# A change to a kernel

A Trainium2 kernel in Tile for eight cores. Each change is traced through the code before it is run; then its result is given, and at the end why.

## The inputs

From the reference program:

~~~python
kernel_name = 'mk_seq_preln_d1_jaxref_r8_388b5b'
_drawn_inputs = setup_float32
def setup_float32(seed: int=0):
    np.random.seed(seed)
    _w = jnp.asarray
    def _L0_attn_setup():
        import jax, jax.numpy as jnp
        import numpy as np
        B, T, D = (4, 512, 128)
        def _rmsnorm(y, w):
            return y * jax.lax.rsqrt(jnp.mean(y * y, axis=-1, keepdims=True) + 1e-06) * w
        key = jax.random.key(0)
        ks = jax.random.split(key, 6)
        std = np.sqrt(2.0 / D).astype(np.float32)
        return {'x': jax.random.normal(ks[0], (B, T, D), dtype=jnp.float32), 'Wr': jax.random.normal(ks[1], (D, D), dtype=jnp.float32) * std, 'Wk': jax.random.normal(ks[2], (D, D), dtype=jnp.float32) * std, 'Wv': jax.random.normal(ks[3], (D, D), dtype=jnp.float32) * std, 'Wo': jax.random.normal(ks[4], (D, D), dtype=jnp.float32) * std, 'decay': jnp.ones((D,), dtype=jnp.float32) * 0.99, 'ln_w': jnp.ones((D,), dtype=jnp.float32)}
    _L0_attn_in = _L0_attn_setup()
    def _L0_ffn_setup():
        import jax, jax.numpy as jnp
        import numpy as np
        NUM_EXPERTS = 8
        IN_FEATURES = 128
        HIDDEN_FEATURES = 512
        GATE_DIM = 16
        EPS = 0.0001
        key = jax.random.key(0)
        ks = jax.random.split(key, 7)
        hidden_states = jax.random.normal(ks[0], (1, 256, IN_FEATURES), dtype=jnp.float32)
        wg_red = jax.random.normal(ks[1], (GATE_DIM, IN_FEATURES), dtype=jnp.float32) * 0.02
        wg = jax.random.normal(ks[2], (NUM_EXPERTS, GATE_DIM), dtype=jnp.float32)
        w1 = jax.random.uniform(ks[3], (NUM_EXPERTS, IN_FEATURES, HIDDEN_FEATURES), dtype=jnp.float32)
        b1 = jax.random.uniform(ks[4], (NUM_EXPERTS, HIDDEN_FEATURES), dtype=jnp.float32)
        w2 = jax.random.uniform(ks[5], (NUM_EXPERTS, HIDDEN_FEATURES, IN_FEATURES), dtype=jnp.float32)
        b2 = jax.random.uniform(ks[6], (NUM_EXPERTS, IN_FEATURES), dtype=jnp.float32)
        return {'hidden_states': hidden_states, 'wg_red': wg_red, 'wg': wg, 'w1': w1, 'b1': b1, 'w2': w2, 'b2': b2}
    _L0_ffn_in = _L0_ffn_setup()
    _d = {'L0_attn_x': _L0_attn_in['x'], 'L0_attn_Wr': _L0_attn_in['Wr'], 'L0_attn_Wk': _L0_attn_in['Wk'], 'L0_attn_Wv': _L0_attn_in['Wv'], 'L0_attn_Wo': _L0_attn_in['Wo'], 'L0_attn_decay': _L0_attn_in['decay'], 'L0_attn_ln_w': _L0_attn_in['ln_w'], 'L0_ffn_wg_red': _L0_ffn_in['wg_red'], 'L0_ffn_wg': _L0_ffn_in['wg'], 'L0_ffn_w1': _L0_ffn_in['w1'], 'L0_ffn_b1': _L0_ffn_in['b1'], 'L0_ffn_w2': _L0_ffn_in['w2'], 'L0_ffn_b2': _L0_ffn_in['b2']}
    _x0 = _d['L0_attn_x']
    _d['L0_attn_x'] = jax.random.normal(jax.random.fold_in(jax.random.key(0), 1), (4, 1024, 128), dtype=_x0.dtype)
    del _x0
    return _d
def setup_float32(seed=0):
    import zlib
    import numpy as np
    out = dict(_drawn_inputs(seed))
    spreads = {'L0_attn_decay': (0.9900000095367432, 0.2), 'L0_attn_ln_w': (1.0, 0.6)}
    factors = {'L0_ffn_b1': 8.0, 'L0_ffn_b2': 8.0}
    for name, (base, spread) in spreads.items():
        noise = np.random.default_rng([zlib.crc32(name.encode()), seed]).standard_normal(out[name].shape)
        drawn = base * np.exp(spread * noise) if base else spread * noise
        out[name] = jnp.asarray(drawn.astype(out[name].dtype))
    for name, factor in factors.items():
        out[name] = (out[name] * factor).astype(out[name].dtype)
    return out
def setup_inputs():
    return {k: jnp.asarray(v).astype(jnp.bfloat16) for k, v in setup_float32(0).items()}
~~~

## The kernel

This version passes the check below. Lines that stand in the diff are not repeated here, as marked.

~~~python
import numpy as np
from concourse import bass, mybir
F32 = mybir.dt.float32
F16 = mybir.dt.float16
BF16 = mybir.dt.bfloat16
I32 = mybir.dt.int32
ALU = mybir.AluOpType
ACT = mybir.ActivationFunctionType
AX = mybir.AxisListType
ENG = mybir.EngineType
def input_shard_spec():
    return {"L0_attn_x": (("core_a", "core_b"), "hbm", None)}
def kernel(tc, ins, outs):
    nc = tc.nc
    out = outs[0]
    V, S, T, G = nc.vector, nc.scalar, nc.tensor, nc.gpsimd
    LNEXP, EXPTANH, GELU = "natural_log_exp_and_others", "exp_and_others", "gelu_and_others"
    with tc.sbuf_pool(name="sb", bufs=1) as sb, tc.psum_pool(name="ps", bufs=1) as ps:
        def tile(shape, dt, name):
            return sb.tile(shape, dt, name=name)
        B = ps.tile([128, 8, 512], F32, name="B")
        BH = B[:].bitcast(BF16)
        x = tile([128, 4, 128], BF16, "x")
        W = {n: tile([128, 128], BF16, n) for n in ("Wk", "Wv", "Wr", "Wo")}
        dl = tile([128, 2], BF16, "dl")
        wgT = tile([16, 8], BF16, "wgT")
        wgr = tile([16, 128], BF16, "wgr")
        b1r = tile([128, 128], BF16, "b1r")
        b2s = tile([8, 128], BF16, "b2s")
        w1 = tile([128, 8, 512], BF16, "w1")
        w2 = tile([128, 8, 4, 128], BF16, "w2")
        nc.sync.dma_start(out=x[:], in_=ins["L0_attn_x"][:, :, :].flatten().rearrange("(p i d) -> p i d", p=128, i=4))
        nc.scalar.dma_start(out=W["Wk"][:], in_=ins["L0_attn_Wk"][:, :])
        nc.sync.dma_start(out=dl[:, 0:1], in_=ins["L0_attn_decay"][:].rearrange("(p o) -> p o", o=1))
        nc.scalar.dma_start(out=W["Wv"][:], in_=ins["L0_attn_Wv"][:, :])
        nc.sync.dma_start(out=wgT[:], in_=ins["L0_ffn_wg"][:, :].rearrange("e g -> g e"))
        nc.sync.dma_start(out=wgr[:], in_=ins["L0_ffn_wg_red"][:, :])
        nc.sync.dma_start(out=W["Wr"][:], in_=ins["L0_attn_Wr"][:, :])
        nc.sync.dma_start(out=W["Wo"][:], in_=ins["L0_attn_Wo"][:, :])
        nc.sync.dma_start(out=dl[:, 1:2], in_=ins["L0_attn_ln_w"][:].rearrange("(p o) -> p o", o=1))
        for g in range(4):
            nc.sync.dma_start(out=b1r[32 * g : 32 * g + 32, :], in_=ins["L0_ffn_b1"][:, :].rearrange("e (c p) -> (e c) p", p=128))
        nc.sync.dma_start(out=b2s[:], in_=ins["L0_ffn_b2"][:, :])
        for h in range(2):
            es = slice(4 * h, 4 * h + 4)
            nc.sync.dma_start(out=w1[:, es, :], in_=ins["L0_ffn_w1"][es, :, :].rearrange("e d h -> d e h"))
# ... lines 47 to 60 stand in the diff
        V.memset(crall[:, 17:72:18], 512.0)
# ... lines 62 to 85 stand in the diff
            V.bn_stats(st1[:, i, :], x[:, i, :])
# ... lines 87 to 148 stand in the diff
            kv[:].rearrange("d p i -> d (p i)"), 0.0, ALU.mult, ALU.add,
        )
# ... lines 151 to 201 stand in the diff
        carry = tile([128, 1], F32, "carry")
        V.tensor_tensor(junk[:], every[:], crt[:, 0:8], ALU.mult)
        V.tensor_reduce(carry[:], junk[:], AX.X, ALU.add)
# ... lines 205 to 243 stand in the diff
            S.activation(ysq[:, 2 * hh : 2 * hh + 2, :], y[:, 2 * hh : 2 * hh + 2, :], ACT.Square)
        for i in range(4):
            T.matmul(ms_ps[:, i : i + 1], lhsT=ysq[:, i, :], rhs=onec[:], start=True, stop=True)
        ov = B[:, 2:4, 0:274].rearrange("p b (i n) -> p b i n", i=2)
        for i in range(4):
            o_i = ov[:, i // 2, i % 2, :]
            T.matmul(o_i[:, 128:137], lhsT=y[:, i, :], rhs=rhsO[:, 128:137], start=True, stop=False)
            T.matmul(o_i[:, 128:137], lhsT=y[:, i, :], rhs=rhsO[:, 137:146], start=False, stop=True)
            T.matmul(o_i[:, 0:128], lhsT=y[:, i, :], rhs=rhsO[:, 0:128], start=True, stop=True)
        rs = tile([128, 4], F32, "rs")
        rsqrt(rs[:], ms_ps, eps[:, 1:2], "rms")
        HB = (0, 1, 4, 5)
# ... lines 256 to 262 stand in the diff
        x2c = tile([128, 4, 128], F32, "x2c")
        def x2c_(i):
            V.scalar_tensor_tensor(x2c[:, i, :], ov[:, i // 2, i % 2, 0:128], rs[:, i : i + 1], xc[:, i, :], ALU.mult, ALU.add)
        lg = tile([128, 4, 8], F32, "lg")
        V.tensor_tensor(lg[:], lg9[:, :, 0:8], xg[:], ALU.add)
        x2c_(0)
        mx = tile([128, 4], F32, "mx")
        V.tensor_reduce(mx[:], lg[:], AX.X, ALU.max)
        mxb = mx[:].unsqueeze(2).to_broadcast([128, 4, 8])
        x2c_(1)
        oh0 = tile([128, 4, 8], F32, "oh0")
        V.tensor_tensor(oh0[:], lg[:], mxb, ALU.is_equal)
        x2c_(2)
        oh1 = tile([128, 4, 8], F32, "oh1")
        V.tensor_tensor(oh1[:], oh0[:], prio[:], ALU.mult)
        x2c_(3)
        pm = tile([128, 4], F32, "pm")
        V.tensor_reduce(pm[:], oh1[:], AX.X, ALU.max)
        oh = tile([128, 4, 8], BF16, "oh")
        V.tensor_tensor(oh[:], oh1[:], pm[:].unsqueeze(2).to_broadcast([128, 4, 8]), ALU.is_equal)
        rk_ps = B[:, 6, 64:96].rearrange("p (i e) -> p i e", i=4)
        T.matmul(rk_ps, lhsT=ones8[:], rhs=eC[:], start=True, stop=False)
        T.matmul(rk_ps, lhsT=U8[:], rhs=oh[:], start=False, stop=False)
        T.matmul(
            rk_ps.rearrange("p (h j) e -> p h j e", h=2)[:, :, 1, :], lhsT=ones8[:],
            rhs=oh[:].rearrange("p (h j) e -> p h j e", h=2)[:, :, 0, :], start=False, stop=True,
        )
        ss2 = tile([128, 4], F32, "ss2")
        sq2 = tile([128, 128], BF16, "sq2")
        for i in range(4):
            S.activation(sq2[:], x2c[:, i, :], ACT.Square, accum_out=ss2[:, i : i + 1])
        rstd2 = tile([128, 4], F32, "rstd2")
        rsqrt(rstd2[:], ss2[:], eps[:, 0:1], "2", scale=1.0 / 128.0)
# ... lines 296 to 306 stand in the diff
        pe = tile([128, 4, 8], F32, "pe")
        V.tensor_tensor(pe[:], rk_ps, oh[:], ALU.mult)
        pos = tile([128, 4], F32, "pos")
        V.tensor_reduce(pos[:], pe[:], AX.X, ALU.add)
        ovmf = tile([128, 4], F32, "ovmf")
        V.tensor_scalar(ovmp[:, 4:8], pos[:], 512.0, None, ALU.is_ge)
        P = tile([128, 4, 512], BF16, "P")
        for i in range(4):
            V.tensor_scalar(P[:, i, :], io512[:], pos[:, i : i + 1], None, ALU.is_equal)
            if i == 1:
                ovr_ps = B[:, 6, 96:101]
                T.matmul(ovr_ps, lhsT=U8[:], rhs=ovmp[:, 4:9], start=True, stop=False)
                for k in range(1, 5):
                    T.matmul(ovr_ps, lhsT=ones8[:], rhs=ovmp[:, 4 - k : 9 - k], start=False, stop=k == 4)
                ovr = tile([128, 5], F32, "ovr")
                V.tensor_copy(ovr[:], ovr_ps)
                ovf = tile([128, 1], I32, "ovf")
# ... lines 324 to 345 stand in the diff
        xsv = tile([128, 32], BF16, "xsv")
        XB = (7, 6)
        def gather(h):
            for j in range(2):
                T.matmul(B[:, XB[h], :], lhsT=xn2[:, 2 * h + j, :], rhs=P[:, 2 * h + j, :], start=j == 0, stop=j == 1)
        gather(0)
# ... lines 352 to 369 stand in the diff
        PT = tile([128, 4, 512], BF16, "PT")
        PTv = tile([128, 2, 512], BF16, "PTv")
        hV = [tile([128, 4, 4, 32], BF16, f"hV{g}") for g in range(2)]
        pr = tile([128, 512], F16, "pr")
        allr = tile([128, 8, 512], BF16, "allr")
        def w1c(e, c):
            return w1[:, e, 128 * c : 128 * c + 128]
        def up(h, g):
            hp = B[:, HB[g], :].rearrange("p (e c s) -> p e c s", e=2, c=4)
            for q in range(2):
                e = 2 * g + q
                for c in range(4):
                    T.matmul(hp[:, q, c, :], lhsT=w1c(e, c), rhs=xsT[:, h, 64 * e : 64 * e + 64], start=False, stop=q == 1 and c == 3)
            S.activation(hT[h][g][:], hp, ACT.Gelu)
# ... lines 384 to 390 stand in the diff
            V.tensor_copy(osb[:, h, g, :], B[:, OB[h], cs])
        UB = ((6, 0), (2, 0))
        def back(h):
            b, o_ = UB[h]
            for j in range(2):
                i = 2 * h + j
                u = B[:, b, o_ + 128 * j : o_ + 128 * j + 128]
                for g in range(2):
                    T.matmul(u, lhsT=PTv[:, g, 128 * i : 128 * i + 128], rhs=osv[:, g, :], start=g == 0, stop=False)
                for g in range(4):
                    T.matmul(u, lhsT=PT[:, g, 128 * i : 128 * i + 128], rhs=osb[:, h, g, :], start=False, stop=g == 3)
            for j in range(2):
                i = 2 * h + j
                u = B[:, b, o_ + 128 * j : o_ + 128 * j + 128]
                V.scalar_tensor_tensor(fin[:, i, :], u, score[:, i : i + 1], x2[:, i, :], ALU.mult, ALU.add)
        def send(h):
            with tc.collective(replica_groups=[list(range(8))], shared_outs=[allr[:]], sems=1) as cc:
                (recv,) = cc.sems
                fs = slice(256 * h, 256 * h + 256)
                inc = cc.remote_dma_broadcast_einops(allr[:, :, fs], fin[:, 2 * h : 2 * h + 2, :].rearrange("p i d -> p (i d)"), remote_sem=recv, repeat="R p f -> S p R f")
                cc.wait_inc(recv, inc, acquire=[allr[:, :, fs]])
            nc.sync.dma_start(out=out[:, :, :].flatten().rearrange("(r p f) -> p r f", r=8, p=128)[:, :, fs], in_=allr[:, :, fs])
# ... lines 413 to 422 stand in the diff
                    for c in range(4):
                        T.matmul(hp[:, q, c, :], lhsT=w1c(4 * g + q, c), rhs=xsv[:], start=False, stop=q == 3 and c == 3)
                S.activation(hV[g][:], hp, ACT.Gelu)
            for g in range(4):
                V.tensor_scalar(PT[:, g, :], pr[:], slot[:, g : g + 1], None, ALU.is_equal)
            for g in range(2):
                V.tensor_scalar(PTv[:, g, :], pr[:], slotv[:, g : g + 1], None, ALU.is_equal)
            for g in range(4):
                down(0, g)
# ... lines 432 to 438 stand in the diff
                V.tensor_copy(osv[:, g, :], B[:, 6, cs])
            for g in range(4):
                up(1, g)
            back(0)
        with cmp.Else():
            for i in range(4):
                T.transpose(BH[:, 6, 128 * i : 128 * i + 128], xn2[:, i, :], ident[:])
            xn2T = tile([128, 512], BF16, "xn2T")
            V.tensor_copy(xn2T[:], BH[:, 6, 0:512])
            wt = tile([128, 4, 8], F32, "wt")
            V.tensor_tensor(wt[:], oh[:], score[:].unsqueeze(2).to_broadcast([128, 4, 8]), ALU.mult)
            acc = tile([128, 4, 128], F32, "acc")
            V.tensor_copy(acc[:], x2[:])
            for e in range(8):
                hD = tile([128, 4, 512], BF16, f"hD{e % 2}") if e < 2 else hDs[e % 2]
                hDs = [hD, None] if e == 0 else [hDs[0], hD] if e == 1 else hDs
                for c in range(4):
                    h_p = B[:, HB[c], :]
                    T.matmul(h_p, lhsT=b1r[0:32, :], rhs=ident[0:32, 4 * e + c : 4 * e + c + 1].to_broadcast([32, 512]), start=True, stop=False)
                    T.matmul(h_p, lhsT=w1c(e, c), rhs=xn2T[:], start=False, stop=True)
                    S.activation(hD[:, c, :], h_p, ACT.Gelu)
                oe = B[:, 2 + e % 2, :].rearrange("p (i d) -> p i d", i=4)
                for i in range(4):
                    T.matmul(oe[:, i, :], lhsT=ident[0:8, e : e + 1].to_broadcast([8, 128]), rhs=b2s[:], start=True, stop=False)
                    for c in range(4):
                        T.matmul(oe[:, i, :], lhsT=hD[:, c, i * 128 : (i + 1) * 128], rhs=w2[:, e, c, :], start=False, stop=c == 3)
                for i in range(4):
                    dst = fin if e == 7 else acc
                    V.scalar_tensor_tensor(dst[:, i, :], oe[:, i, :], wt[:, i, e : e + 1], acc[:, i, :], ALU.mult, ALU.add)
        send(0)
        with tc.If(flag == 0, preferred_fallthrough_block=True):
            for g in range(4):
                down(1, g)
            back(1)
        send(1)
        sched.__exit__(None, None, None)
~~~

## The check

Each version is built for the chip and then run in the instruction-level simulator with its race detector on. The run must end, and the outputs must be finite and agree with the reference within bounds. A version can fail by a data race, a semaphore race, a deadlock, NaN or inf, wrong values, a read of memory that it has not written, or a refusal by the build. The simulator fills memory that was never written with NaN and refuses most reads of bytes that still belong to an earlier tile. Tile gives a tile its slot at its first write; tiles of one tag take their slots in the order in which the code first writes them, while other ready work may be reordered; a deadlock over slots is found when the kernel is built.

## Change 1, to the kernel above

~~~diff
--- before.py
+++ after.py
@@ -47,14 +47,32 @@
         for h in range(2):
             es = slice(4 * h, 4 * h + 4)
             nc.sync.dma_start(out=w2[:, es, :, :], in_=ins["L0_ffn_w2"][es, :, :].rearrange("e (c p) d -> p e c d", p=128))
-        sched = tc.manual_schedule(engines={ENG.Activation, ENG.DVE, ENG.PE})
+        sched = tc.manual_schedule(engines={ENG.Activation, ENG.DVE, ENG.PE, ENG.Pool})
         sched.__enter__()
         S.preload_act_table_set(LNEXP)
         ident = tile([128, 128], BF16, "ident")
         V.memset(ident[:], 0.0)
+        ones8 = tile([128, 128], BF16, "ones8")
+        V.memset(ones8[:], 8.0)
         G.affine_select(out=ident[:], in_=ident[:], compare_op=ALU.not_equal, fill=1.0, base=0, pattern=[[-1, 128]], channel_multiplier=1)
         tcol = tile([128, 512], F32, "tcol")
         G.iota(tcol[:], pattern=[[1, 4], [4, 128]], base=0, channel_multiplier=0, allow_small_or_imprecise_dtypes=True)
+        U8 = tile([128, 128], BF16, "U8")
+        G.affine_select(out=U8[:], in_=ones8[:], compare_op=ALU.is_gt, fill=0.0, base=0, pattern=[[1, 128]], channel_multiplier=-1)
+        prio = tile([128, 4, 8], F32, "prio")
+        G.iota(prio[:], pattern=[[0, 4], [-1, 8]], base=8, channel_multiplier=0, allow_small_or_imprecise_dtypes=True)
+        eC = tile([128, 4, 8], BF16, "eC")
+        G.iota(eC[:], pattern=[[0, 4], [1, 8]], base=0, channel_multiplier=0, allow_small_or_imprecise_dtypes=True)
+        io512 = tile([128, 512], F16, "io512")
+        G.iota(io512[:], pattern=[[1, 8], [8, 64]], base=0, channel_multiplier=0, allow_small_or_imprecise_dtypes=True)
+        iov = tile([128, 32], F16, "iov")
+        G.iota(iov[:], pattern=[[8, 32]], base=0, channel_multiplier=0, allow_small_or_imprecise_dtypes=True)
+        slot = tile([128, 4], F32, "slot")
+        for q in range(2):
+            G.iota(slot[64 * q : 64 * q + 64, :], pattern=[[2, 4]], base=q, channel_multiplier=8, allow_small_or_imprecise_dtypes=True)
+        slotv = tile([128, 2], F32, "slotv")
+        for q in range(4):
+            G.iota(slotv[32 * q : 32 * q + 32, :], pattern=[[4, 2]], base=512 + q, channel_multiplier=8, allow_small_or_imprecise_dtypes=True)
         crall = tile([128, 72], F32, "crall")
         V.memset(crall[:], 0.0)
         V.memset(crall[:, 9:72:20], 1.0)
@@ -62,24 +80,24 @@
         crt = tile([128, 9], F32, "crt")
         pid = V.partition_id()
         V.tensor_copy(crt[:].unsqueeze(1), crall[:].rearrange("p (r f) -> p r f", r=8)[:, bass.ds(pid, 1), :])
-        ones = tile([128, 128], BF16, "ones")
-        V.memset(ones[:], 1.0)
-        ones8 = tile([128, 128], BF16, "ones8")
-        V.memset(ones8[:], 8.0)
         eps = tile([128, 3], F32, "eps")
         V.memset(eps[:, 0:1], 1e-5)
         V.memset(eps[:, 1:2], 4e-6)
         V.memset(eps[:, 2:3], 1.0)
+        warm = tile([128, 512], BF16, "warm")
+        V.memset(warm[:], 0.0)
+        o16 = tile([16, 128], F32, "o16")
+        V.memset(o16[:], 1.0)
         onec = tile([128, 1], BF16, "onec")
         V.memset(onec[:], 1.0 / 128.0)
         avg = tile([128, 128], F32, "avg")
         V.memset(avg[:], 1.0 / 128.0)
-        o16 = tile([16, 128], F32, "o16")
-        V.memset(o16[:], 1.0)
         g3 = tile([128, 25], BF16, "g3")
         V.memset(g3[:, 24:25], 1.0 / 128.0)
         ovmp = tile([128, 12], BF16, "ovmp")
         V.memset(ovmp[:], 0.0)
+        ones = tile([128, 128], BF16, "ones")
+        V.memset(ones[:], 1.0)
         st1 = tile([128, 4, 6], F32, "st1")
         mv1 = tile([128, 4, 2], F32, "mv1")
         for i in range(4):
@@ -87,62 +105,77 @@
         for i in range(4):
             V.bn_aggr(mv1[:, i, :], st1[:, i, :])
         ld = tile([128, 4], F32, "ld")
-        G.tensor_scalar(ld[:, 0:1], dl[:, 0:1], -1.0, 40.0, ALU.mult, ALU.min)
-        S.activation(ld[:, 1:2], ld[:, 0:1], ACT.Exp)
-        S.activation(ld[:, 2:3], ld[:, 1:2], ACT.Ln, bias=eps[:, 2:3])
-        G.tensor_scalar(ld[:, 3:4], ld[:, 2:3], -1.0, float(np.log(np.float32(1e-7))), ALU.mult, ALU.max)
-        lgd = ld[:, 3:4]
-        sc = tile([128, 2], F32, "sc")
-        G.tensor_scalar(sc[:, 1:2], lgd, crt[:, 8:9], float(np.log(1e10)), ALU.mult, ALU.add)
+        V.tensor_scalar(ld[:, 0:1], dl[:, 0:1], -1.0, 40.0, ALU.mult, ALU.min)
         def rsqrt(out_ap, in_ap, bias, nm, scale=1.0):
             t = tile(list(out_ap.shape), F32, "ln_" + nm)
             S.activation(t[:], in_ap, ACT.Ln, bias=bias, scale=scale)
             S.activation(out_ap, t[:], ACT.Exp, scale=-0.5)
         rstd1 = tile([128, 4], F32, "rstd1")
         rsqrt(rstd1[:], mv1[:, :, 1], eps[:, 0:1], "1")
+        S.activation(ld[:, 1:2], ld[:, 0:1], ACT.Exp)
+        S.activation(ld[:, 2:3], ld[:, 1:2], ACT.Ln, bias=eps[:, 2:3])
+        xn_ps = BH[:, 1, 0:512].rearrange("p (i f) -> p i f", i=4)
+        xr_ps = BH[:, 1, 512:1024].rearrange("p (i f) -> p i f", i=4)
         wT_ps = BH[:, 0, 0:512].rearrange("p (j f) -> p j f", j=4)
-        for j, n in enumerate(("Wk", "Wv", "Wr", "Wo")):
-            T.transpose(wT_ps[:, j, :], W[n][:], ident[:])
+        def warm_up(n):
+            for _ in range(n):
+                T.matmul(B[:, 7, :], lhsT=warm[:, 0:128], rhs=warm[:], start=True, stop=True)
+        for i in range(4):
+            T.transpose(xr_ps[:, i, :], x[:, i, :], ident[:])
+        T.transpose(wT_ps[:, 0, :], W["Wk"][:], ident[:])
+        T.transpose(wT_ps[:, 1, :], W["Wv"][:], ident[:])
         wT = tile([128, 3, 128], BF16, "wT")
+        xn = tile([128, 4, 128], BF16, "xn")
+        for i in range(4):
+            V.tensor_scalar(xn[:, i, :], x[:, i, :], mv1[:, i, 0:1], rstd1[:, i : i + 1], ALU.subtract, ALU.mult)
+            T.transpose(xn_ps[:, i, :], xn[:, i, :], ident[:])
+        lgd = ld[:, 3:4]
+        sc = tile([128, 2], F32, "sc")
+        V.tensor_scalar(lgd, ld[:, 2:3], -1.0, float(np.log(np.float32(1e-7))), ALU.mult, ALU.max)
+        V.tensor_scalar(sc[:, 1:2], lgd, crt[:, 8:9], float(np.log(1e10)), ALU.mult, ALU.add)
+        g10 = tile([128, 512], F32, "g10")
+        S.activation(g10[:], tcol[:], ACT.Exp, bias=sc[:, 1:2], scale=lgd)
+        S.activation(sc[:, 0:1], lgd, ACT.Exp)
+        V.tensor_copy(wT[:, 0:2, :], wT_ps[:, 0:2, :])
         wg2 = tile([16, 8], F32, "wg2")
-        G.tensor_tensor(wg2[:], wgT[:], wgT[:], ALU.mult)
+        V.tensor_tensor(wg2[:], wgT[:], wgT[:], ALU.mult)
         T.matmul(B[:, 5, 0:8], lhsT=o16[:], rhs=wg2[:], start=True, stop=True)
         T.matmul(B[:, 5, 8:16], lhsT=wgr[:], rhs=wgT[:], start=True, stop=True)
+        xnT = tile([128, 4, 128], BF16, "xnT")
+        V.tensor_copy(xnT[:], xn_ps)
         gi = tile([128, 8], F32, "gi")
+        gi2 = tile([128, 8], F32, "gi2")
         V.tensor_scalar(gi[:], B[:, 5, 0:8], 1e-8, None, ALU.max)
-        gi2 = tile([128, 8], F32, "gi2")
-        xn = tile([128, 4, 128], BF16, "xn")
-        for i in range(4):
-            V.tensor_scalar(xn[:, i, :], x[:, i, :], mv1[:, i, 0:1], rstd1[:, i : i + 1], ALU.subtract, ALU.mult)
-        xn_ps = BH[:, 1, 0:512].rearrange("p (i f) -> p i f", i=4)
-        xr_ps = BH[:, 1, 512:1024].rearrange("p (i f) -> p i f", i=4)
-        for i in range(4):
-            T.transpose(xn_ps[:, i, :], xn[:, i, :], ident[:])
         rsqrt(gi2[:], gi[:], 0.0, "gi")
-        S.activation(sc[:, 0:1], lgd, ACT.Exp)
-        V.tensor_copy(wT[:], wT_ps[:, 0:3, :])
-        xnT = tile([128, 4, 128], BF16, "xnT")
-        S.copy(xnT[:, 0:2, :], xn_ps[:, 0:2, :])
-        V.tensor_copy(xnT[:, 2:4, :], xn_ps[:, 2:4, :])
-        g10 = tile([128, 512], F32, "g10")
-        S.activation(g10[:], tcol[:], ACT.Exp, bias=sc[:, 1:2], scale=lgd)
-        Edec = tile([128, 512], F32, "Edec")
-        S.activation(Edec[:], tcol[:], ACT.Exp, bias=lgd, scale=lgd)
+        S.preload_act_table_set(EXPTANH)
         xnf = xnT[:].rearrange("p i f -> p (i f)")
-        for j in range(3):
+        for j in range(2):
             T.matmul(B[:, 2 + j, :], lhsT=wT[:, j, :], rhs=xnf, start=True, stop=True)
+        T.transpose(wT_ps[:, 2, :], W["Wr"][:], ident[:])
+        T.transpose(wT_ps[:, 3, :], W["Wo"][:], ident[:])
+        V.tensor_copy(wT[:, 2, :], wT_ps[:, 2, :])
+        T.matmul(B[:, 4, :], lhsT=wT[:, 2, :], rhs=xnf, start=True, stop=True)
         k_ps, v_ps, r_ps = B[:, 2, :], B[:, 3, :], B[:, 4, :]
         g0 = tile([128, 8], F32, "g0")
         V.tensor_tensor(g0[:], B[:, 5, 8:16], gi2[:], ALU.mult)
         T.matmul(B[:, 5, 16:24], lhsT=avg[:], rhs=g0[:], start=True, stop=True)
         lnw = tile([128, 1], F32, "lnw")
+        G.tensor_scalar(eC[:], eC[:], 1.0 / 1024.0, None, ALU.mult)
+        xc = tile([128, 4, 128], F32, "xc")
+        G.tensor_tensor(xc[:], x[:], mv1[:, :, 0:1].to_broadcast([128, 4, 128]), ALU.subtract)
         G.tensor_copy(lnw[:], dl[:, 1:2])
         kg = tile([128, 512], F32, "kg")
         V.scalar_tensor_tensor(kg[:], g10[:], 1.0, k_ps, ALU.min, ALU.mult)
+        gc = tile([128, 8], F32, "gc")
+        V.tensor_tensor(gc[:], g0[:], B[:, 5, 16:24], ALU.subtract)
         kv = tile([128, 128, 4], F32, "kv")
         V.tensor_tensor(kv[:].rearrange("d p i -> d i p"), kg[:].rearrange("d (i p) -> d i p", i=4), v_ps.rearrange("d (i p) -> d i p", i=4), ALU.mult)
-        gc = tile([128, 8], F32, "gc")
-        V.tensor_tensor(gc[:], g0[:], B[:, 5, 16:24], ALU.subtract)
+        gr = tile([128, 2, 8], F32, "gr")
+        G.tensor_copy(g3[:, 0:8], gc[:])
+        G.tensor_tensor(gr[:, 0, :], gc[:], g3[:, 0:8], ALU.subtract)
+        G.tensor_copy(g3[:, 8:16], gr[:, 0, :])
+        G.tensor_tensor(gr[:, 1, :], gr[:, 0, :], g3[:, 8:16], ALU.subtract)
+        G.tensor_copy(g3[:, 16:24], gr[:, 1, :])
         st = tile([128, 128, 4], F32, "st")
         V.tensor_tensor_scan(
             st[:].rearrange("d p i -> d (p i)"), sc[:, 0:1].to_broadcast([128, 512]),
@@ -151,51 +184,41 @@
         mine = tile([128, 1], F32, "mine")
         every = tile([128, 8], F32, "every")
         V.tensor_copy(mine[:], st[:, 127, 3:4])
+        Edec = tile([128, 512], F32, "Edec")
+        S.activation(Edec[:], tcol[:], ACT.Exp, bias=lgd, scale=lgd)
+        th = tile([128, 512], F32, "th")
+        S.activation(th[:], r_ps, ACT.Tanh, scale=0.5)
+        r2 = tile([128, 512], F32, "r2")
+        S.activation(r2[:], th[:], ACT.Identity, bias=eps[:, 2:3])
+        xrT = tile([128, 4, 128], BF16, "xrT")
+        S.copy(xrT[:], xr_ps)
+        rE = tile([128, 512], F32, "rE")
+        G.tensor_tensor(rE[:], r2[:], Edec[:], ALU.mult)
         with tc.collective(replica_groups=[list(range(8))], shared_outs=[every[:]], sems=1) as cc:
             (recv,) = cc.sems
             inc = cc.remote_dma_broadcast_einops(every[:].unsqueeze(2), mine[:], remote_sem=recv, repeat="R p f -> S p R f")
             cc.wait_inc(recv, inc, acquire=[every[:]])
-        xc = tile([128, 4, 128], F32, "xc")
-        for i in range(4):
-            G.tensor_scalar(xc[:, i, :], x[:, i, :], mv1[:, i, 0:1], None, ALU.subtract)
-        gr = tile([128, 2, 8], F32, "gr")
-        G.tensor_copy(g3[:, 0:8], gc[:])
-        G.tensor_tensor(gr[:, 0, :], gc[:], g3[:, 0:8], ALU.subtract)
-        G.tensor_copy(g3[:, 8:16], gr[:, 0, :])
-        G.tensor_tensor(gr[:, 1, :], gr[:, 0, :], g3[:, 8:16], ALU.subtract)
-        G.tensor_copy(g3[:, 16:24], gr[:, 1, :])
-        th = tile([128, 512], F32, "th")
-        xrT = tile([128, 4, 128], BF16, "xrT")
-        S.preload_act_table_set(EXPTANH)
-        S.activation(th[:], r_ps, ACT.Tanh, scale=0.5)
-        S.preload_act_table_set(LNEXP)
-        for i in range(4):
-            T.transpose(xr_ps[:, i, :], x[:, i, :], ident[:])
-        S.copy(xrT[:], xr_ps)
-        r2 = tile([128, 512], F32, "r2")
-        G.tensor_scalar(r2[:], th[:], 1.0, None, ALU.add)
-        rE = tile([128, 512], F32, "rE")
-        G.tensor_tensor(rE[:], r2[:], Edec[:], ALU.mult)
-        y1 = tile([128, 512], F32, "y1")
-        V.scalar_tensor_tensor(
-            y1[:].rearrange("d (i p) -> d i p", i=4), th[:].rearrange("d (i p) -> d i p", i=4), 1.0,
-            st[:].rearrange("d p i -> d i p"), ALU.add, ALU.mult,
-        )
         T.matmul(B[:, 5, 32:57], lhsT=W["Wo"][:], rhs=g3[:], start=True, stop=True)
         for i in range(4):
             for q in range(3):
                 T.matmul(B[:, 5, 64 + 8 * i : 72 + 8 * i], lhsT=xrT[:, i, :], rhs=g3[:, 8 * q : 8 * q + 8], start=q == 0, stop=q == 2)
+        y1 = tile([128, 512], F32, "y1")
+        V.tensor_tensor(
+            y1[:].rearrange("d (i p) -> d i p", i=4), r2[:].rearrange("d (i p) -> d i p", i=4),
+            st[:].rearrange("d p i -> d i p"), ALU.mult,
+        )
+        S.preload_act_table_set(LNEXP)
         hs = tile([128, 25], F32, "hs")
-        V.tensor_copy(hs[:], B[:, 5, 32:57])
+        S.copy(hs[:], B[:, 5, 32:57])
         rhsO = tile([128, 146], BF16, "rhsO")
         V.tensor_scalar(rhsO[:, 0:128], wT_ps[:, 3, :], hs[:, 24:25], lnw[:], ALU.subtract, ALU.mult)
         xg = tile([128, 4, 8], F32, "xg")
         S.copy(xg[:].rearrange("p i e -> p (i e)"), B[:, 5, 64:96])
         h9 = tile([128, 2, 9], F32, "h9")
         G.tensor_tensor(h9[:, 0, 0:8], hs[:, 0:8], hs[:, 8:16], ALU.add)
+        G.tensor_copy(h9[:, 0, 8:9], hs[:, 24:25])
         G.tensor_tensor(h9[:, 0, 0:8], h9[:, 0, 0:8], hs[:, 16:24], ALU.add)
-        G.tensor_copy(h9[:, 0, 8:9], hs[:, 24:25])
-        G.tensor_scalar(h9[:, 1, :], h9[:, 0, :], lnw[:], None, ALU.mult)
+        G.tensor_tensor(h9[:, 1, :], h9[:, 0, :], lnw[:].to_broadcast([128, 9]), ALU.mult)
         G.tensor_copy(rhsO[:, 128:137], h9[:, 1, :])
         G.tensor_tensor(rhsO[:, 137:146], h9[:, 1, :], rhsO[:, 128:137], ALU.subtract)
         junk = tile([128, 8], F32, "junk")
@@ -205,39 +228,6 @@
         y = tile([128, 4, 128], BF16, "y")
         for hh in range(2):
             V.scalar_tensor_tensor(y[:, 2 * hh : 2 * hh + 2, :].rearrange("d i p -> d (i p)"), rE[:, 256 * hh : 256 * hh + 256], carry[:], y1[:, 256 * hh : 256 * hh + 256], ALU.mult, ALU.add)
-        U8 = tile([128, 128], BF16, "U8")
-        G.affine_select(out=U8[:], in_=ones8[:], compare_op=ALU.is_gt, fill=0.0, base=0, pattern=[[1, 128]], channel_multiplier=-1)
-        prio = tile([128, 4, 8], F32, "prio")
-        G.iota(prio[:], pattern=[[0, 4], [-1, 8]], base=8, channel_multiplier=0, allow_small_or_imprecise_dtypes=True)
-        eC = tile([128, 4, 8], BF16, "eC")
-        G.iota(eC[:], pattern=[[0, 4], [1, 8]], base=0, channel_multiplier=0, allow_small_or_imprecise_dtypes=True)
-        G.tensor_scalar(eC[:], eC[:], 1.0 / 1024.0, None, ALU.mult)
-        io512 = tile([128, 512], F16, "io512")
-        G.iota(io512[:], pattern=[[1, 8], [8, 64]], base=0, channel_multiplier=0, allow_small_or_imprecise_dtypes=True)
-        iov = tile([128, 32], F16, "iov")
-        G.iota(iov[:], pattern=[[8, 32]], base=0, channel_multiplier=0, allow_small_or_imprecise_dtypes=True)
-        sel1 = tile([128, 8, 64], BF16, "sel1")
-        sel1v = tile([64, 16, 32], BF16, "sel1v")
-        sel2 = tile([8, 4, 2, 64], BF16, "sel2")
-        sel2v = tile([8, 2, 4, 32], BF16, "sel2v")
-        G.memset(sel1[:], 0.0)
-        G.memset(sel1v[:], 0.0)
-        G.memset(sel2[:], 0.0)
-        G.memset(sel2v[:], 0.0)
-        for g in range(4):
-            r = slice(32 * g, 32 * g + 32)
-            G.affine_select(out=sel1[r, :, :], in_=sel1[r, :, :], compare_op=ALU.not_equal, fill=1.0, base=-8 * g, pattern=[[-1, 8], [0, 64]], channel_multiplier=1)
-        for g in range(2):
-            r = slice(32 * g, 32 * g + 32)
-            G.affine_select(out=sel1v[r, :, :], in_=sel1v[r, :, :], compare_op=ALU.not_equal, fill=1.0, base=-16 * g, pattern=[[-1, 16], [0, 32]], channel_multiplier=1)
-        G.affine_select(out=sel2[:], in_=sel2[:], compare_op=ALU.not_equal, fill=1.0, base=0, pattern=[[-2, 4], [-1, 2], [0, 64]], channel_multiplier=1)
-        G.affine_select(out=sel2v[:], in_=sel2v[:], compare_op=ALU.not_equal, fill=1.0, base=0, pattern=[[-4, 2], [-1, 4], [0, 32]], channel_multiplier=1)
-        slot = tile([128, 4], F32, "slot")
-        for q in range(2):
-            G.iota(slot[64 * q : 64 * q + 64, :], pattern=[[2, 4]], base=q, channel_multiplier=8, allow_small_or_imprecise_dtypes=True)
-        slotv = tile([128, 2], F32, "slotv")
-        for q in range(4):
-            G.iota(slotv[32 * q : 32 * q + 32, :], pattern=[[4, 2]], base=512 + q, channel_multiplier=8, allow_small_or_imprecise_dtypes=True)
         ysq = tile([128, 4, 128], BF16, "ysq")
         ms_ps = B[:, 6, 0:4]
         for hh in range(2):
@@ -256,7 +246,7 @@
         def bias1():
             for g in range(4):
                 r = slice(32 * g, 32 * g + 32)
-                T.matmul(B[:, HB[g], :], lhsT=b1r[r, :], rhs=sel1[r, :, :].rearrange("k j s -> k (j s)"), start=True, stop=False)
+                T.matmul(B[:, HB[g], :].rearrange("p (j s) -> p j s", j=8), lhsT=b1r[r, :], rhs=ident[r, 40 * g : 40 * g + 8].unsqueeze(2).to_broadcast([32, 8, 64]), start=True, stop=False)
         rsb = rs[:].rearrange("p (b i) -> p b i", b=2).unsqueeze(3)
         lg9 = tile([128, 4, 9], F32, "lg9")
         V.tensor_tensor(lg9[:].rearrange("p (b i) e -> p b i e", b=2), ov[:, :, :, 128:137], rsb.to_broadcast([128, 2, 2, 9]), ALU.mult)
@@ -296,11 +286,15 @@
         xn2 = tile([128, 4, 128], BF16, "xn2")
         for i in range(2):
             S.mul(xn2[:, i, :], x2c[:, i, :], rstd2[:, i : i + 1])
-        for i in range(2, 4):
-            G.tensor_scalar(xn2[:, i, :], x2c[:, i, :], rstd2[:, i : i + 1], None, ALU.mult)
         lm = tile([128, 4, 8], F32, "lm")
         G.tensor_tensor(lm[:], lg[:], mxb, ALU.subtract)
-        G.tensor_tensor(lm[:], lm[:], rstd2[:].unsqueeze(2).to_broadcast([128, 4, 8]), ALU.mult)
+        m2 = tile([128, 4], F32, "m2")
+        G.tensor_tensor(m2[:], lg9[:, :, 8], mv1[:, :, 0], ALU.add)
+        om = tile([128, 6, 4], F32, "om")
+        G.tensor_scalar(om[:, 2, :], pm[:], -1.0, 520.0, ALU.mult, ALU.add)
+        r2b = rstd2[:].unsqueeze(2)
+        G.tensor_tensor(lm[:], lm[:], r2b.to_broadcast([128, 4, 8]), ALU.mult)
+        G.tensor_tensor(xn2[:, 2:4, :], x2c[:, 2:4, :], r2b[:, 2:4, :].to_broadcast([128, 2, 128]), ALU.mult)
         ex = tile([128, 4, 8], F32, "ex")
         S.activation(ex[:], lm[:], ACT.Exp)
         S.preload_act_table_set(GELU)
@@ -324,22 +318,15 @@
                 V.tensor_scalar(ovf[:], ovr[:, 4:5], 256.0, None, ALU.is_gt)
         bias1()
         G.tensor_scalar(ovmf[:], pos[:], 512.0, None, ALU.is_ge)
-        om = tile([128, 6, 4], F32, "om")
         G.tensor_scalar(om[:, 0, :], ovmf[:], -4096.0, 4096.0, ALU.mult, ALU.add)
         G.tensor_tensor(om[:, 1, :], om[:, 0, :], ovr[:, 0:4], ALU.add)
-        Pv = tile([128, 4, 32], BF16, "Pv")
-        for i in range(4):
-            G.tensor_scalar(Pv[:, i, :], iov[:], om[:, 1, i : i + 1], None, ALU.is_equal)
-        G.tensor_scalar(om[:, 2, :], pm[:], -1.0, 520.0, ALU.mult, ALU.add)
         G.tensor_tensor(om[:, 3, :], om[:, 2, :], ovr[:, 0:4], ALU.add)
         G.tensor_tensor(om[:, 3, :], om[:, 3, :], pos[:], ALU.subtract)
         G.tensor_tensor(om[:, 4, :], om[:, 3, :], ovmf[:], ALU.mult)
         G.tensor_tensor(om[:, 5, :], om[:, 4, :], pos[:], ALU.add)
+        Pv = tile([128, 4, 32], BF16, "Pv")
         dg = tile([128, 4, 128], F16, "dg")
-        for i in range(4):
-            G.tensor_scalar(dg[:, i, :], ident[:], om[:, 5, i : i + 1], None, ALU.mult)
-        m2 = tile([128, 4], F32, "m2")
-        G.tensor_tensor(m2[:], lg9[:, :, 8], mv1[:, :, 0], ALU.add)
+        G.tensor_tensor(dg[:], ident[:].unsqueeze(1).to_broadcast([128, 4, 128]), om[:, 5, :].unsqueeze(2).to_broadcast([128, 4, 128]), ALU.mult)
         x2 = tile([128, 4, 128], F32, "x2")
         G.tensor_tensor(x2[:], x2c[:], m2[:].unsqueeze(2).to_broadcast([128, 4, 128]), ALU.add)
         xsT = tile([128, 2, 512], BF16, "xsT")
@@ -352,18 +339,12 @@
         V.tensor_copy(xsT[:, 0, 0:256], B[:, 7, 0:256])
         V.tensor_copy(xsT[:, 0, 256:512], B[:, 7, 256:512])
         gather(1)
-        for i in range(4):
-            T.matmul(B[:, 3, 0:32], lhsT=xn2[:, i, :], rhs=Pv[:, i, :], start=i == 0, stop=i == 3)
-        V.tensor_copy(xsv[:], B[:, 3, 0:32])
-        V.tensor_copy(xsT[:, 1, :], B[:, 6, :])
-        for i in range(4):
-            T.matmul(B[:, 2, 128 * i : 128 * i + 128], lhsT=ones[:], rhs=dg[:, i, :], start=True, stop=True)
         sume = tile([128, 4], F32, "sume")
         score = tile([128, 4], F32, "score")
         V.tensor_reduce(sume[:], ex[:], AX.X, ALU.add)
         V.reciprocal(score[:], sume[:])
         fin = tile([128, 4, 128], BF16, "fin")
-        flag = nc.values_load(ovf[0:1, 0:1], engines=[ENG.PE, ENG.DVE, ENG.Activation, ENG.Pool, ENG.SP])
+        flag = nc.values_load(ovf[0:1, 0:1], engines=[ENG.PE, ENG.DVE, ENG.Activation])
         hT = [[tile([128, 2, 4, 64], BF16, f"hT{h}{g}") for g in range(4)] for h in range(2)]
         osb = tile([128, 2, 4, 128], BF16, "osb")
         osv = tile([128, 2, 128], BF16, "osv")
@@ -384,7 +365,7 @@
         OB = (7, 7)
         def down(h, g):
             cs = slice(128 * g, 128 * g + 128)
-            T.matmul(B[:, OB[h], cs], lhsT=sel2[:, g, :, :].rearrange("k q s -> k (q s)"), rhs=b2s[:], start=True, stop=False)
+            T.matmul(B[:, OB[h], cs], lhsT=ident[0:8, 2 * g : 2 * g + 2].unsqueeze(2).to_broadcast([8, 2, 64]), rhs=b2s[:], start=True, stop=False)
             for c in range(4):
                 for q in range(2):
                     T.matmul(B[64 * q : 64 * q + 64, OB[h], cs], lhsT=hT[h][g][:, q, c, :], rhs=w2[:, 2 * g + q, c, :], start=False, stop=c == 3)
@@ -413,10 +394,17 @@
         with tc.If(flag == 0, preferred_fallthrough_block=True) as cmp:
             for g in range(4):
                 up(0, g)
+            V.tensor_tensor(Pv[:], iov[:].unsqueeze(1).to_broadcast([128, 4, 32]), om[:, 1, :].unsqueeze(2).to_broadcast([128, 4, 32]), ALU.is_equal)
+            for i in range(4):
+                T.matmul(B[:, 3, 0:32], lhsT=xn2[:, i, :], rhs=Pv[:, i, :], start=i == 0, stop=i == 3)
+            V.tensor_copy(xsT[:, 1, :], B[:, 6, :])
+            V.tensor_copy(xsv[:], B[:, 3, 0:32])
+            for i in range(4):
+                T.matmul(B[:, 2, 128 * i : 128 * i + 128], lhsT=ones[:], rhs=dg[:, i, :], start=True, stop=True)
             V.tensor_copy(pr[:], B[:, 2, :])
             for g in range(2):
                 r = slice(32 * g, 32 * g + 32)
-                T.matmul(B[:, 2 + g, :], lhsT=b1r[r, :], rhs=sel1v[r, :, :].rearrange("k j s -> k (j s)"), start=True, stop=False)
+                T.matmul(B[:, 2 + g, :].rearrange("p (j s) -> p j s", j=16), lhsT=b1r[r, :], rhs=ident[r, 48 * g : 48 * g + 16].unsqueeze(2).to_broadcast([32, 16, 32]), start=True, stop=False)
             for g in range(2):
                 hp = B[:, 2 + g, :].rearrange("p (e c s) -> p e c s", e=4, c=4)
                 for q in range(4):
@@ -432,7 +420,7 @@
             bias1()
             for g in range(2):
                 cs = slice(256 + 128 * g, 384 + 128 * g)
-                T.matmul(B[:, 6, cs], lhsT=sel2v[:, g, :, :].rearrange("k q s -> k (q s)"), rhs=b2s[:], start=True, stop=False)
+                T.matmul(B[:, 6, cs], lhsT=ident[0:8, 4 * g : 4 * g + 4].unsqueeze(2).to_broadcast([8, 4, 32]), rhs=b2s[:], start=True, stop=False)
                 for c in range(4):
                     for q in range(4):
                         T.matmul(B[32 * q : 32 * q + 32, 6, cs], lhsT=hV[g][:, q, c, :], rhs=w2[:, 4 * g + q, c, :], start=False, stop=c == 3, tile_position=(0, 32 * q))
~~~

### Trace

1. The diff in order.
   - Schedule: `ENG.Pool` joins `manual_schedule`. `ones8` moves up, and the constants `U8`, `prio`, `eC`, `io512`, `iov`, `slot`, `slotv` are now written near the top on Pool.
   - Constants: `warm` [128,512] BF16 is new; `o16` and `ones` move.
   - Prologue: the `ld` and `sc` arithmetic moves from Pool to Vector. `xr_ps` transposes (bank 1, upper half) come before `xn_ps` (lower half). `wT_ps` (bank 0) is filled and copied in two parts. `warm_up` is defined on bank 7.
   - Middle: `xc` becomes one Pool op, the `g3` split moves up, `r2` goes to Scalar, `y1` uses `r2`, and the table preloads move.
   - Selectors: `sel1`, `sel1v`, `sel2`, `sel2v` are removed and replaced by broadcast slices of `ident`.
   - Routing: `om[:, 2, :]` and `m2` move up. `xn2[:, 2:4]`, `lm` and `dg` use broadcast tensor ops.
   - Branch: `Pv`, `xsv`, `xsT[:, 1]` and the `dg` matmuls move into the `If`. `flag` is loaded on three engines instead of five.

2. Can Pool deadlock, now that it is pinned to code order? A wait cycle would need an instruction that waits for something standing later in the code. `U8` reads `ones8`, and `V.memset(ones8[:], 8.0)` stands before it. `affine_select` on `ident` follows its memset. `xc` follows `bn_aggr`. The `g3` chain follows `gc`. `rE` follows `r2` and `Edec`, which need `r_ps`, `tcol` and `lgd`, not the collective. Every Pool producer precedes its reader, and no core withholds its send of `mine` for another core's `mine`. No cycle.

3. Are the decay values intact? `ld[:,0:1]` is written by Vector, then Exp into 1 and Ln into 2, then `V.tensor_scalar(lgd, ld[:, 2:3], ...)` writes column 3. `sc[:,1:2]` reads `lgd` and `crt[:, 8:9]`, whose copy stands earlier. `g10` and `sc[:,0:1]` follow. `eps[:, 2:3]` holds 1.0. The formulas are unchanged.

4. Activation tables. Ln and Exp for `rstd1`, `ld`, `g10` and `gi2` all precede `S.preload_act_table_set(EXPTANH)`. After it come Exp (`Edec`), Tanh (`th`), Identity (`r2`) and a copy. The Trainium skill's ScalarE page puts exp and tanh together in `exp_and_others`, with copy and identity as filler in every set. `preload_act_table_set(LNEXP)` then precedes `rsqrt(rs[:], ...)`. Scalar is pinned, so this order holds.

5. Bank 1 in the prologue. One bank is 2 KiB, or 1024 BF16: `xn_ps` is 0:512 and `xr_ps` is 512:1024. Raw `x` transposes for i = 0 to 3 fill the upper half, then each `xn` transpose fills 128 columns of the lower half. A transpose overwrites and clears only bits, not data, so the upper half survives. `V.tensor_copy(xnT[:], xn_ps)` and later `S.copy(xrT[:], xr_ps)` read one bank from two engines. Would that collide? `B` is one tile, and Tile serializes same-bank pairs of different engines within a tensor. That orders them.

6. Bank 0. Transposes 0 and 1 are copied to `wT[:, 0:2]`; then 2 and 3 are written and `wT[:, 2]` is copied before `T.matmul(B[:, 4, :], lhsT=wT[:, 2, :]...)`. `wT_ps[:, 3]` is read by `rhsO` before `bias1` rewrites bank 0. Before `bias1`, bank 5 sees several `start=True` groups, but each finishes before the next begins: 0:8, 8:16, 16:24, 32:57, then three matmuls for each i. None of these sums loses its bits.

7. Middle arithmetic. `r2 = th + 1`, so `r2 * st` equals the earlier `(th + 1) * st`. In `h9`, column 8 is copied before the multiply by `lnw` broadcast to 9 columns. `hs` is copied from PSUM by Scalar, which may read it; every new Pool operand (`x`, `mv1`, `gc`, `r2`, `hs`, `om` and `ident` among them) is in SBUF.

8. Does the `ident` slice equal `sel1`? Old: row k of group g is 1 where k - 8g - j = 0. New: row 32g + k, column 40g + j, is 1 where k = 8g + j. For g = 0 columns are 0:8; g = 1, 40:48; g = 3, 120:128, inside 128. Equal. `sel1v`: column 48g + j gives k = 16g + j; g = 1 uses 48:64. Equal. `sel2`: k = 2g + q, columns up to 8. `sel2v`: k = 4g + q. All equal. `ident` rows `r` start on the same partitions as `b1r[r, :]`, and the four row groups still write four separate banks.

9. Shapes of those operands. The moving form is [32,8,64] into an output viewed as [128,8,64], and [32,16,32] into [128,16,32]. The stationary form is [8,2,64] or [8,4,32], 128 columns with an inner step of 0. Both take partitions from dim 0. A step-0 stationary stands elsewhere in `ident[0:8, e : e + 1].to_broadcast([8, 128])`, but that one has a single free dimension. Could the builder refuse two? The printed lines hold no such check, and the Trainium skill's operand layout has room for several free steps. This stays a small residual risk.

10. Routing values. `om[:, 2]` needs `pm`, `m2` needs `lg9` and `mv1`, and all are earlier. `lm` is multiplied by `rstd2` before `ex`. `xn2` 0:2 is Scalar's and 2:4 Pool's, so all four parts precede `gather`. `dg` multiplies `ident` by `om[:, 5]` per i, the old product. `ovmf`, `om[:,0]`, `om[:,1]` keep their order.

11. The code moved into the `If`. Trip by trip: `up(0, 0..3)` uses banks 0, 1, 4, 5 and `xsT[:, 0]`, already copied. `Pv` is then written by Vector from `iov` and `om[:, 1]`, shape [128,4,32]. Four matmuls accumulate bank 3, 0:32. `xsT[:, 1]` reads bank 6 from `gather(1)`, and `xsv` reads bank 3. Bank 2 gets four 128-column products; `pr` copies it. Only then do the bias matmuls with `start=True` rewrite banks 2 and 3. `osv` work reuses bank 6 after that `xsT` copy, and `up(1, g)` follows it too. Every read precedes its overwrite.

12. Does the `Else` branch miss something? It reads `xn2`, `oh`, `score`, `x2`, `b1r`, `ident`, `w1`, `w2`, `b2s`; not `Pv`, `xsv`, `xsT` or `pr`. Its transposes overwrite unread bank 6 data, harmless there. The second `If` has the same flag, and its `hT`, `PT`, `PTv` and `osv` come from the first.

13. `flag` engines. Every printed instruction in both branches is on PE, Vector or Scalar; `Pv` now runs on Vector, and DMA and collective sends are outside. Lines 384 to 390 and 432 to 438 are partly left out; the visible ends are Vector copies. Do Pool and SP need the value? No printed body gives them work under it. The finding is that three engines cover the bodies, though the builder's branch handling is not shown.

14. Unused and removed names. `warm` is written but no printed line calls `warm_up`, and bank 7 would be rewritten by `gather(0)` with `start=True` anyway. No printed line still names a `sel` tile. Those four free 3584 bytes per partition; `warm` adds 1024. Space shrinks.

15. Forecast: no ordering, value or initialization fault follows from the printed lines. The riskiest new access is the in-branch reuse of banks 2 and 3, closed by `V.tensor_copy(pr[:], B[:, 2, :])` and the `xsv` copy before the bias matmuls. Remaining doubt lies in build acceptance of the two-dimensional step-0 stationary and the three-engine flag. A pass is expected.

Verdict before the run: it passes the check (chance of passing: 80 in 100).

### Result

The version was refused by the build.

~~~text
AssertionError: matmul: the stationary operand (lhsT) lowers to [[128, 8], [1, 2], [0, 64]], which must be a [K, M] pattern with exactly one free dimension (got 3 dims including the partition dim); slice or rearrange lhsT so its free dims merge (the compiler back end: "RHS AP can only have one free dimension")
~~~

## Trying a fix

The doubt that step 9 left open is the fault. In `[[128, 8], [1, 2], [0, 64]]`, the 8 is the partitions of `ident[0:8, ...]`. The pair `[1, 2]` walks columns 2g and 2g+1, and `[0, 64]` is the broadcast. Steps 1 and 0 cannot merge, so the stationary operand in `down` keeps two free dimensions where the build allows one. The change set this off when it replaced the `sel2` slice. The `sel2v` replacement, `[8, 4, 32]`, has the same slip. One repair is to supply 128 contiguous columns with the same values. Copying the broadcast of `ident[0:8, 0:8]` once into two small tiles does that for every g and keeps each bias a single matmul. The `sel1` and `sel1v` replacements are moving operands, built earlier without complaint, so they stay.

~~~diff
--- before.py
+++ after.py
@@ -74,4 +74,8 @@
         for q in range(4):
             G.iota(slotv[32 * q : 32 * q + 32, :], pattern=[[4, 2]], base=512 + q, channel_multiplier=8, allow_small_or_imprecise_dtypes=True)
+        sel2 = tile([8, 8, 64], BF16, "sel2")
+        G.tensor_copy(sel2[:], ident[0:8, 0:8].unsqueeze(2).to_broadcast([8, 8, 64]))
+        sel2v = tile([8, 8, 32], BF16, "sel2v")
+        G.tensor_copy(sel2v[:], ident[0:8, 0:8].unsqueeze(2).to_broadcast([8, 8, 32]))
         crall = tile([128, 72], F32, "crall")
         V.memset(crall[:], 0.0)
@@ -366,5 +370,5 @@
         def down(h, g):
             cs = slice(128 * g, 128 * g + 128)
-            T.matmul(B[:, OB[h], cs], lhsT=ident[0:8, 2 * g : 2 * g + 2].unsqueeze(2).to_broadcast([8, 2, 64]), rhs=b2s[:], start=True, stop=False)
+            T.matmul(B[:, OB[h], cs], lhsT=sel2[:, 2 * g : 2 * g + 2, :].rearrange("k q s -> k (q s)"), rhs=b2s[:], start=True, stop=False)
             for c in range(4):
                 for q in range(2):
@@ -421,5 +425,5 @@
             for g in range(2):
                 cs = slice(256 + 128 * g, 384 + 128 * g)
-                T.matmul(B[:, 6, cs], lhsT=ident[0:8, 4 * g : 4 * g + 4].unsqueeze(2).to_broadcast([8, 4, 32]), rhs=b2s[:], start=True, stop=False)
+                T.matmul(B[:, 6, cs], lhsT=sel2v[:, 4 * g : 4 * g + 4, :].rearrange("k q s -> k (q s)"), rhs=b2s[:], start=True, stop=False)
                 for c in range(4):
                     for q in range(4):
~~~

Each slice is now contiguous, 2 × 64 or 4 × 32 columns, and merges into one free dimension of 128. Column 64q + s selects row 2g + q, and column 32q + s selects row 4g + q, as before. The two tiles take 1024 + 512 bytes per partition, less than the change freed. Both copies follow the writing of `ident` on Pool. The remaining risk is a second fault hidden behind the build's refusal, such as the three-engine `flag` or the pinned Pool order. Chance of passing: 86 in 100.

The patched version passed the check.

The run confirms that the two flattened stationaries build and that values, races and the three-engine `flag` pass the check; the patched version was not run on a chip. The patch cures the fault. It gives up part of the change: two of the four selector tiles return, and two copies join the pinned Pool order. Vector could make them as well, after `ident` is written. The two matmul edits were not tested apart.

## Why change 1 failed

These two free dimensions merge only when the outer step equals the inner step times the inner count. Here 1 would have to equal 0 × 64, or 0 × 32 in the overflow line. The rule of one free dimension comes from the message. Before the change the old selectors were written out as tiles and flattened with `rearrange("k q s -> k (q s)")`, which left one run of 128 columns.

On a chip. The build refuses this version, so no program exists and nothing reaches a chip.

The trace in hindsight. Step 9 went wrong. It identified the operand exactly, "[8,2,64] or [8,4,32], 128 columns with an inner step of 0", and asked "Could the builder refuse two?" It then answered from the general operand layout, which "has room for several free steps", and from the absence of a printed check. A general tensor layout does not settle what one operand of one instruction may take.

The printed code gave a warning. The old matmuls flattened their stationary selectors into one free run, and the `Else` form `ident[0:8, e : e + 1].to_broadcast([8, 128])` has one free dimension, as step 9 itself noticed. The old moving selectors were flattened in the same way, so the flattening was a hint and no proof. The merge of the steps was not worked out. Step 15 carries the error on: it calls the reuse of banks 2 and 3 the riskiest access, leaves the stationary as a remaining doubt and expects a pass. Its other doubt, the three-engine `flag`, was unfounded, since the patched version keeps that line and passes. Step 13 is also wrong that lines 384 to 390 and 432 to 438 are partly left out: the hunks that begin at 384 and 432 print all seven lines of each. They hold only PE work and a call of `bias1()`, so its finding on the engines stands.

Step 14's byte count is right: `sel1` and `sel1v` 1024 each, `sel2` 1024, `sel2v` 512, in all 3584. Its phrase "Space shrinks" counts `warm`, 1024, and holds.

To carry over. When a change gives a matmul a new view as `lhsT`, sliced, rearranged or broadcast, lower it to step and count pairs and check that the free dimensions merge into one; a repeated column block of step 0 under a stepping column does not, while views of the same form were accepted as the moving operand here.
